# A change to a kernel

A Trainium2 kernel in Tile for eight cores. Each change is traced through the code before it is run; then its result is given, and at the end why.

## The inputs

From the reference program:

~~~python
kernel_name = 'mk_xattn_seq_d1_seqx_r8_24beea'
~~~

The reference program's inputs, by name, type and shape, before any split over the cores:

~~~text
x: bfloat16 [4, 256, 160]
ctx_2048: bfloat16 [4, 1601, 256]
fside_S_0: bfloat16 [256]
L0_xattn_W_q: bfloat16 [160, 160]
L0_xattn_W_k: bfloat16 [256, 160]
L0_xattn_W_v: bfloat16 [256, 160]
L0_xattn_W_k_ip: bfloat16 [256, 160]
L0_xattn_W_v_ip: bfloat16 [256, 160]
L0_xattn_W_out: bfloat16 [160, 160]
L0_xattn_b_out: bfloat16 [160]
~~~

## The kernel

This version passes the check below.

~~~python
import numpy as np
import concourse.bass as bass
import concourse.tile as tile
from concourse import mybir
BF = mybir.dt.bfloat16
F32 = mybir.dt.float32
AF = mybir.ActivationFunctionType
OP = mybir.AluOpType
AX = mybir.AxisListType
NG, NJ = 5, 3
W = 280
UW = 269
SCALE = 8.0 ** -0.5
LN_SCALE = float(2.0 ** 20)
LIMIT = 60.0
def input_shard_spec():
    b = ("core_a", "core_b")
    return {"x": (b, "hbm", None), "ctx_2048": (b, None, None), "fside_S_0": ("hbm",)}
def kernel(tc, ins, outs):
    nc = tc.nc
    out = outs[0]
    x, ctx, fs = ins["x"], ins["ctx_2048"], ins["fside_S_0"]
    wq, wk, wv = ins["L0_xattn_W_q"], ins["L0_xattn_W_k"], ins["L0_xattn_W_v"]
    wki, wvi = ins["L0_xattn_W_k_ip"], ins["L0_xattn_W_v_ip"]
    wo, bo = ins["L0_xattn_W_out"], ins["L0_xattn_b_out"]
    from contextlib import ExitStack
    with ExitStack() as es:
        sb = es.enter_context(tc.tile_pool(name="sb", bufs=1))
        wk_pool = es.enter_context(tc.tile_pool(name="wkp", bufs=2))
        ps = es.enter_context(tc.tile_pool(name="ps", bufs=1, space=bass.MemoryType.PSUM))
        vcopy, acopy, pcopy = nc.vector.tensor_copy, nc.scalar.copy, nc.gpsimd.tensor_copy
        def bank(shape, dt=F32, name="bk", tag="ub"):
            return ps.tile(shape, dt, name=name, tag=tag, bufs=2)
        EC = [sb.tile([128, 12, W], BF, name=f"EC{c}") for c in range(4)]
        main = ctx[0, 0:1536, :].rearrange("(p c) e -> p c e", c=12)
        eye = sb.tile([128, 128], BF, name="eye")
        m16 = sb.tile([128, 4, 4], F32, name="m16")
        maskt = sb.tile([128, 4], F32, name="maskt")
        MK = sb.tile([128, 4, 128], BF, name="MK")
        xt = sb.tile([128, 160], BF, name="xt")
        WQ = sb.tile([80, 2, 160], BF, name="WQ")
        WK = sb.tile([128, 2, 160], BF, name="WK")
        WVI = sb.tile([128, 2, 164], BF, name="WVI")
        WKI = sb.tile([128, 2, 160], BF, name="WKI")
        WVP = sb.tile([128, 2, 160], BF, name="WVP")
        WW = sb.tile([48, 5, 160], BF, name="WW")
        fsb = sb.tile([128, 1], BF, name="fsb")
        bob = sb.tile([1, 160], BF, name="bob")
        tl = sb.tile([65, 256], BF, name="tl")
        ET5 = sb.tile([128, 2, 5, W], BF, name="ET5")
        warm = sb.tile([128, 512], BF, name="warm")
        ones = sb.tile([128, 128], BF, name="ones")
        one1 = sb.tile([1, 64], BF, name="one1")
        ET_ = mybir.EngineType
        order = es.enter_context(ExitStack())
        order.enter_context(tc.manual_schedule(engines={ET_.PE, ET_.Activation, ET_.DVE, ET_.Pool}))
        nc.scalar.preload_act_table_set("natural_log_exp_and_others")
        nc.vector.memset(warm[:], 0.0)
        nc.vector.memset(eye[:], 1.0)
        nc.vector.memset(m16[:], 1.0)
        nc.gpsimd.affine_select(eye[:], eye[:], [[-1, 128]], OP.is_equal, 0.0, base=0, channel_multiplier=1)
        nc.gpsimd.affine_select(m16[:], m16[:], [[-8, 4], [-32, 4]], OP.is_ge, 0.0, base=0, channel_multiplier=1)
        nc.gpsimd.affine_select(m16[:], m16[:], [[8, 4], [32, 4]], OP.is_ge, 0.0, base=7, channel_multiplier=-1)
        nc.vector.tensor_reduce(maskt[:], m16[:], AX.X, OP.add)
        vcopy(MK[:], maskt[:].unsqueeze(2).to_broadcast([128, 4, 128]))
        nc.sync.dma_start(out=EC[0][:, 0:4, 8:264], in_=main[:, 0:4, :])
        nc.scalar.dma_start(out=xt[:], in_=x[0, :, :])
        nc.gpsimd.dma_start(out=tl[:], in_=ctx[0, 1536:1601, :])
        nc.sync.dma_start(out=WQ[:], in_=wq[:, :].rearrange("(p a) c -> p a c", a=2))
        nc.scalar.dma_start(out=WK[:], in_=wk[:, :].rearrange("(p a) c -> p a c", a=2))
        nc.sync.dma_start(out=EC[0][:, 4:8, 8:264], in_=main[:, 4:8, :])
        nc.scalar.dma_start(out=WVI[:, :, 0:160], in_=wv[:, :].rearrange("(p a) c -> p a c", a=2))
        nc.sync.dma_start(out=EC[0][:, 8:12, 8:264], in_=main[:, 8:12, :])
        nc.sync.dma_start(out=fsb[:], in_=fs[:].rearrange("(p a) -> p a", a=1))
        nc.sync.dma_start(out=bob[:], in_=bo[:].rearrange("(a c) -> a c", a=1))
        nc.sync.dma_start(out=WKI[:], in_=wki[:, :].rearrange("(p a) c -> p a c", a=2))
        nc.sync.dma_start(out=WVP[:], in_=wvi[:, :].rearrange("(p a) c -> p a c", a=2))
        nc.sync.dma_start(out=WW[0:32, :, :], in_=wo[:, :].rearrange("(g p) o -> p g o", p=32))
        nc.sync.dma_start(out=EC[1][:, :, 8:264], in_=main[:, :, :])
        for j in range(4):
            for hf in range(2):
                nc.sync.dma_start(out=ET5[32 * j:32 * j + 32, hf, :, 8:264],
                                  in_=ctx[0, 1536 + 32 * hf:1568 + 32 * hf, :].unsqueeze(1).to_broadcast([32, 5, 256]))
        nc.sync.dma_start(out=EC[2][:, :, 8:264], in_=main[:, :, :])
        nc.sync.dma_start(out=EC[3][:, :, 8:264], in_=main[:, :, :])
        for c in range(4):
            nc.gpsimd.memset(EC[c][:, :, 264:265], 1.0)
        nc.gpsimd.memset(ET5[:, :, :, 264:265], 1.0)
        nc.gpsimd.memset(ones[:], 4.0)
        nc.gpsimd.memset(one1[:], 1.0)
        lnb = sb.tile([128, 2], F32, name="lnb")
        nc.gpsimd.memset(lnb[:, 0:1], 1e-30)
        nc.gpsimd.memset(lnb[:, 1:2], float(0.5 * np.log(LN_SCALE)))
        def rsqrt(ap):
            nc.scalar.activation(ap, ap, AF.Ln, scale=LN_SCALE, bias=lnb[:, 0:1])
            nc.scalar.activation(ap, ap, AF.Exp, scale=-0.5, bias=lnb[:, 1:2])
        wps = bank([128, 512], F32, "wps", "ua")
        def warmup(k, n):
            for _ in range(k):
                nc.tensor.matmul(wps[:, 0:n], warm[:, 0:128], warm[:, 0:n], start=True, stop=True)
        xT = sb.tile([80, 2, 128], BF, name="xT")
        QR = sb.tile([128, 5, 128], BF, name="QR")
        QB = [sb.tile([128, 4, 128], BF, name=f"QB_{g}") for g in range(NG)]
        ETs = [sb.tile([128, 2, 4, 128], BF, name=f"ET_{s}") for s in range(NJ)]
        KG = sb.tile([128, NG, NJ, 128], BF, name="KG")
        VT = sb.tile([128, 12, 164], BF, name="VT")
        def qgroups(lo, hi, q_ps):
            for g in range(lo, hi):
                for a in range(2):
                    for r in range(4):
                        nc.tensor.matmul(q_ps[32 * r:32 * r + 32, g - lo, :], WQ[:, a, 32 * g:32 * g + 32], xT[:, a, :],
                                         start=(a == 0), stop=(a == 1), tile_position=(0, 32 * r), skip_group_check=True)
            return lambda: vcopy(QR[:, lo:hi, :], q_ps)
        def qmask(g):
            nc.vector.tensor_tensor(QB[g][:], QR[:, g, :].unsqueeze(1).to_broadcast([128, 4, 128]), MK[:], OP.mult)
        def transposes(s, tps, engs, halves=(0, 1)):
            for eh in halves:
                for c in range(4):
                    nc.tensor.transpose(tps[eh][:, c, :], EC[0][:, 4 * s + c, 8:264].rearrange("p (e a) -> p a e", a=2)[:, eh, :], eye[:])
            for eh in halves:
                if engs[eh]:
                    engs[eh](ETs[s][:, eh], tps[eh])
        def kproj(s, g0, g1, copy, tag):
            kp = bank([128, g1 - g0, 128], F32, "kp", tag)
            for g in range(g0, g1):
                for eh in range(2):
                    for r in range(4):
                        nc.tensor.matmul(kp[32 * r:32 * r + 32, g - g0, :], WK[:, eh, 32 * g:32 * g + 32],
                                         ETs[s][:, eh, r, :], start=(eh == 0), stop=(eh == 1),
                                         tile_position=(0, 32 * r), skip_group_check=True)
            return lambda: copy(KG[:, g0:g1, s, :], kp[:])
        def slots(e, c0, c1):
            ap = EC[e][:, c0:c1, :]
            return bass.AP(tensor=ap.tensor, offset=ap.offset, ap=[ap.ap[0], [W, c1 - c0], [UW, 2], [1, 8]])
        def vproj(c0, tag):
            vp = bank([128, 2, 164], F32, "vp", tag)
            for i in range(2):
                c = c0 + i
                for eh in range(2):
                    nc.tensor.matmul(vp[:, i, :], ETs[c // 4][:, eh, c % 4, :], WVI[:, eh, :],
                                     start=(eh == 0), stop=(eh == 1))
            def evac():
                vcopy(VT[:, c0:c0 + 2, :], vp[:])
                fill_v(0, 0, c0, c0 + 2)
                fill_ip(0, c0, c0 + 2)
            return evac
        def fill_v(g, pr, c0=0, c1=12):
            h = 4 * g + 2 * pr
            pcopy(slots(2 * (g % 2) + pr, c0, c1),
                  VT[:, c0:c1, 8 * h:8 * h + 16].rearrange("p c (k d) -> p c k d", k=2))
        def fill_ip(c, c0=0, c1=12):
            pcopy(EC[c][:, c0:c1, 265:269], VT[:, c0:c1, 160:164])
        PT, PTT, UB = {}, {}, {}
        def scores(g, s):
            sc = ps.tile([128, 4, 512], F32, name="sc", tag="sc", bufs=1)
            for r in range(4):
                nc.tensor.matmul(sc[:, r, :], KG[32 * r:32 * r + 32, g, s, :],
                                 QB[g][32 * r:32 * r + 32].rearrange("p h s -> p (h s)"),
                                 start=True, stop=True, tile_position=(32 * r, 0))
            pt = wk_pool.tile([128, 4, 4, 128], BF, name="pt", tag="pt", bufs=7)
            nc.scalar.activation(pt[:].rearrange("p r h s -> p r (h s)"), sc[:], AF.Exp, scale=SCALE)
            PT[g, s] = pt
        def ubank(g, j):
            if (g, j) in UB:
                return UB[g, j], False
            UB[g, j] = bank([128, 512], F32, f"ub{j}", "ua" if j < 2 else "ub")
            return UB[g, j], True
        def umain(g, s, heads, stop=False):
            for j in heads:
                ub, first = ubank(g, j)
                e = EC[2 * (g % 2) + j // 2]
                o = 0 if j % 2 == 0 else 8
                for c in range(4):
                    nc.tensor.matmul(ub[:, 0:UW], PT[g, s][:, c, j, :], e[:, 4 * s + c, o:o + UW],
                                     start=(first and c == 0), stop=(stop and c == 3))
        def utail(g, heads, stops=()):
            first = {j: ubank(g, j)[1] for j in heads}
            for hf in range(2):
                n = 32 if hf == 0 else 29
                u = 2 * g + hf
                for j in heads:
                    o = 0 if j % 2 == 0 else 8
                    nc.tensor.matmul(UB[g, j][:, 0:UW], PTT["t"][32 * j:32 * j + n, u // 4, u % 4, :],
                                     ET5[32 * j:32 * j + n, hf, g, o:o + UW],
                                     start=first[j] and hf == 0, stop=j in stops and hf == 1, tile_position=(32 * j, 0))
        warmup(5, 512)
        tp0 = [bank([128, 4, 128], BF, "tp0")[:] for _ in range(2)]
        transposes(0, tp0, (vcopy, None), (0,))
        xT_ps = bank([80, 2, 128], BF, "xT_ps", "ua")
        for a in range(2):
            nc.tensor.transpose(xT_ps[:, a, :], xt[:].rearrange("p (c a) -> p a c", a=2)[:, a, :], eye[:])
        acopy(xT[:], xT_ps[:])
        transposes(0, tp0, (None, vcopy), (1,))
        qgroups(0, 1, bank([128, 1, 128], F32, "q0", "ua")[:])()
        kproj(0, 0, 2, acopy, "ub")()
        qmask(0)
        tt = bank([128, 2, 66], BF, "tt", "ua")
        for eh in range(2):
            nc.tensor.transpose(tt[:, eh, 0:65], tl[:].rearrange("p (e a) -> p a e", a=2)[:, eh, :], eye[0:65, 0:65])
        ETT = sb.tile([128, 2, 65], BF, name="ETT")
        vcopy(ETT[:], tt[:, :, 0:65])
        vcopy(WVI[:, :, 160:164], ETT[:, :, 61:65])
        tp1 = bank([128, 2, 4, 128], BF, "tp1")
        transposes(1, [tp1[:, 0], tp1[:, 1]], (vcopy, vcopy))
        scores(0, 0)
        ev = vproj(0, "ua"), vproj(2, "ua")
        ev[0]()
        kproj(1, 0, 2, vcopy, "ub")()
        ev[1]()
        tp2 = bank([128, 2, 4, 128], BF, "tp2")
        transposes(2, [tp2[:, 0], tp2[:, 1]], (vcopy, vcopy))
        qq = qgroups(1, 5, bank([128, 4, 128], F32, "q_ps")[:])
        qq()
        scores(0, 1)
        umain(0, 0, (0, 1))
        kproj(2, 0, 2, vcopy, "ub")()
        qmask(1)
        ev = vproj(4, "ub"), vproj(6, "ub")
        ev[0](), ev[1]()
        scores(0, 2)
        KTS = sb.tile([128, 5, 64], BF, name="KTS")
        KTB = sb.tile([128, 10, 4, 32], BF, name="KTB")
        VTT = sb.tile([128, 2, 160], BF, name="VTT")
        kt_ps = bank([128, 5, 64], F32, "kt_ps")
        for g in range(NG):
            for eh in range(2):
                for r in range(4):
                    nc.tensor.matmul(kt_ps[32 * r:32 * r + 32, g, :], WK[:, eh, 32 * g:32 * g + 32],
                                     ETT[:, eh, 0:64], start=(eh == 0), stop=(eh == 1),
                                     tile_position=(0, 32 * r), skip_group_check=True)
        vcopy(KTS[:], kt_ps[:])
        nc.vector.tensor_tensor(KTB[:], KTS[:].rearrange("p g (h t) -> p (g h) t", h=2).unsqueeze(2).to_broadcast([128, 10, 4, 32]),
                                MK[:, :, 0:32].unsqueeze(1).to_broadcast([128, 10, 4, 32]), OP.mult)
        umain(0, 1, (0, 1))
        ev = vproj(8, "ub"), vproj(10, "ub")
        ev[0](), ev[1]()
        fill_v(0, 1)
        fill_ip(1)
        scores(1, 0)
        vt_ps = bank([128, 2, 164], F32, "vt_ps")
        for hf in range(2):
            for eh in range(2):
                for k in range(4):
                    nc.tensor.matmul(vt_ps[32 * k:32 * k + 32, hf, :], ETT[:, eh, 32 * hf:32 * hf + 32], WVI[:, eh, :],
                                     start=(eh == 0), stop=(eh == 1), tile_position=(0, 32 * k), skip_group_check=True)
        vcopy(VTT[:], vt_ps[:, :, 0:160])
        vcopy(ET5[:, :, :, 265:269], vt_ps[:, :, 160:164].unsqueeze(2).to_broadcast([128, 2, 5, 4]))
        for j in range(4):
            o = 269 * (j % 2)
            pcopy(ET5[32 * j:32 * j + 32, :, :, o:o + 8],
                  VTT[32 * j:32 * j + 32].rearrange("p h (g q) -> p h g q", g=5)[:, :, :, 8 * j:8 * j + 8])
        kproj(0, 2, 5, vcopy, "ub")()
        umain(0, 2, (0, 1))
        kproj(1, 2, 5, vcopy, "ub")()
        def tails():
            sc = ps.tile([128, 4, 512], F32, name="sc", tag="sc", bufs=1)
            for u in range(10):
                r = u % 4
                nc.tensor.matmul(sc[:, r, 128 * (u // 4):128 * (u // 4) + 128],
                                 KTB[32 * r:32 * r + 32, u].rearrange("p j t -> p (j t)"),
                                 QR[32 * r:32 * r + 32, u // 2, :],
                                 start=True, stop=True, tile_position=(32 * r, 0))
            ptt = sb.tile([128, 3, 4, 128], BF, name="ptt")
            nc.scalar.activation(ptt[:, 0:2].rearrange("p a r s -> p r a s"),
                                 sc[:, :, 0:256].rearrange("p r (a s) -> p r a s", a=2), AF.Exp, scale=SCALE)
            nc.scalar.activation(ptt[:, 2, 0:2], sc[:, 0:2, 256:384], AF.Exp, scale=SCALE)
            PTT["t"] = ptt
        KB = sb.tile([32, 10, 4, 4], BF, name="KB")
        SIP = sb.tile([128, 5, 4, 4], F32, name="SIP")
        Y = sb.tile([128, 5, 48], BF, name="Y")
        ipn = sb.tile([128, 4], F32, name="ipn")
        sq = sb.tile([128, 2, 4], BF, name="sq")
        nc.gpsimd.tensor_tensor(sq[:], ETT[:, :, 61:65], ETT[:, :, 61:65], OP.mult)
        fsf = sb.tile([128, 1], F32, name="fsf")
        ipb = []
        def ip_setup1():
            b = bank([128, 512], F32, "ips")
            ipb.append(b)
            ki = b[0:32, 0:40].rearrange("p (u n) -> p u n", n=4)
            for w, t in ((0, WKI), (1, WVP)):
                for g in range(NG):
                    for eh in range(2):
                        nc.tensor.matmul(ki[:, 5 * w + g, :], t[:, eh, 32 * g:32 * g + 32], ETT[:, eh, 61:65],
                                         start=(eh == 0), stop=(eh == 1), skip_group_check=True)
            for eh in range(2):
                nc.tensor.matmul(b[:, 48:52], ones[:], sq[:, eh, :], start=(eh == 0), stop=(eh == 1),
                                 skip_group_check=True)
            nc.vector.tensor_tensor(KB[:], ki.unsqueeze(2).to_broadcast([32, 10, 4, 4]),
                                    maskt[0:32].unsqueeze(1).unsqueeze(3).to_broadcast([32, 10, 4, 4]), OP.mult)
            nc.vector.tensor_scalar(ipn[:], b[:, 48:52], 4e-24, None, OP.max)
            vcopy(fsf[:], fsb[:])
        def ip_setup2():
            (b,) = ipb
            sip = b[:, 64:144]
            for g in range(NG):
                nc.tensor.matmul(sip[:, 16 * g:16 * g + 16], QR[0:32, g, :], KB[:, g].rearrange("p j n -> p (j n)"),
                                 start=True, stop=True, skip_group_check=True)
            nc.vector.tensor_scalar(SIP[:].rearrange("p g j n -> p (g j n)"), sip, SCALE, None, OP.mult)
        def vo_setup():
            b, b2 = bank([128, 512], F32, "vo"), bank([128, 512], F32, "vo2")
            vw = [b[32:48, 160:480].rearrange("p (g o) -> p g o", o=160),
                  b2[32:48, 0:480].rearrange("p (g o) -> p g o", o=160)]
            for q in range(NG):
                nc.tensor.matmul(vw[q // 2][:, q, :] if q < 2 else vw[1][:, q - 2, :],
                                 KB[:, 5 + q].rearrange("p j n -> p (j n)"), WW[0:32, q, :],
                                 start=True, stop=True, tile_position=(0, 32), skip_group_check=True)
            vcopy(WW[32:48, 0:2, :], vw[0])
            vcopy(WW[32:48, 2:5, :], vw[1])
        kmx = sb.tile([128, 5], F32, name="kmx")
        ktm = sb.tile([128, 5], F32, name="ktm")
        qmx = sb.tile([128, 5], F32, name="qmx")
        zz = sb.tile([128, 5, 16], BF, name="zz")
        flag = sb.tile([1, 1], mybir.dt.int32, name="flag")
        def kbound(g0, g1):
            nc.vector.tensor_reduce(kmx[:, g0:g1], KG[:, g0:g1].rearrange("p g s t -> p g (s t)"), AX.X, OP.max,
                                    apply_absolute_value=True)
        def qbound():
            nc.vector.tensor_reduce(ktm[:], KTS[:], AX.X, OP.max, apply_absolute_value=True)
            nc.vector.tensor_reduce(qmx[:], QR[:], AX.X, OP.max, apply_absolute_value=True)
        def bound():
            nc.vector.tensor_tensor(kmx[:], kmx[:], ktm[:], OP.max)
            nc.vector.tensor_tensor(kmx[:], kmx[:], qmx[:], OP.mult)
            nc.vector.tensor_tensor(zz[:], kmx[:].unsqueeze(2).to_broadcast([128, 5, 16]),
                                    m16[:].rearrange("p j r -> p (j r)").unsqueeze(1).to_broadcast([128, 5, 16]), OP.mult)
        def bound2():
            bd = bank([1, 80], F32, "bd", "ub")
            nc.tensor.matmul(bd[:], ones[:, 0:1], zz[:].rearrange("p g n -> p (g n)"), start=True, stop=True)
            bm = sb.tile([1, 1], F32, name="bm")
            nc.vector.tensor_reduce(bm[:], bd[:], AX.X, OP.max)
            nc.vector.tensor_scalar(flag[:], bm[:], 4.0 * LIMIT / SCALE, None, OP.is_gt)
        US = {}
        def ucopy(g, pr):
            if pr == 0:
                US[g] = wk_pool.tile([128, 2, 1064], F32, name="us", tag="us", bufs=2)
            for j in (2 * pr, 2 * pr + 1):
                b = (j % 2) * UW
                vcopy(US[g][:, pr, b:b + UW], UB[g, j][:, 0:UW])
        def finalize(g, lo=0, hi=2):
            n = hi - lo
            us = US[g]
            junk = wk_pool.tile([128, 256], F32, name="junk", tag="junk", bufs=2)
            mid = us[:, lo:hi, 264:264 + 522].rearrange("p a (b k) -> p a b k", k=261)
            zv = mid[:, :, :, 0]
            ipv = mid[:, :, :, 1:5]
            vv = us[:, lo:hi, 0:1060].rearrange("p a (b k) -> p a b k", k=530)[:, :, :, 0:8]
            rz = wk_pool.tile([128, n, 2], F32, name="rz", tag="rz")
            nc.vector.reciprocal(rz[:], zv)
            nsq = wk_pool.tile([128, n, 2], F32, name="nsq", tag="nsq")
            f = wk_pool.tile([128, n, 2], F32, name="f", tag="f")
            fu = wk_pool.tile([128, 2 * n, 4], F32, name="fu", tag="fu")
            mx = wk_pool.tile([128, 2 * n], F32, name="mx", tag="mx")
            zi = wk_pool.tile([128, 2 * n], F32, name="zi", tag="zi")
            f4 = fu[:].rearrange("p (a b) n -> p a b n", a=n)
            for j in range(2 * lo, 2 * hi):
                e0 = 8 if j % 2 == 0 else UW
                a, b = j // 2 - lo, j % 2
                ev = us[:, j // 2, e0:e0 + 256]
                nc.vector.scalar_tensor_tensor(junk[:], ev, rz[:, a, b:b + 1], ev, OP.mult, OP.mult,
                                               accum_out=nsq[:, a, b:b + 1])
            nc.vector.tensor_tensor(f[:], nsq[:], rz[:], OP.mult)
            nc.vector.tensor_tensor(Y[:, g, 16 * lo:16 * hi].rearrange("p (a b d) -> p a b d", a=n, b=2), vv,
                                    rz[:].unsqueeze(3).to_broadcast([128, n, 2, 8]), OP.mult)
            nc.vector.tensor_tensor(f4, ipv, ipn[:].unsqueeze(1).unsqueeze(1).to_broadcast([128, n, 2, 4]), OP.mult)
            yield
            rsqrt(f[:])
            nc.vector.scalar_tensor_tensor(f[:], f[:], 1e12, rz[:], OP.min, OP.mult)
            nc.vector.tensor_tensor(f4, f4, f[:].unsqueeze(3).to_broadcast([128, n, 2, 4]), OP.mult)
            nc.vector.tensor_tensor(fu[:], fu[:], SIP[:, g, 2 * lo:2 * hi], OP.add)
            nc.vector.tensor_reduce(mx[:], fu[:], AX.X, OP.max)
            nc.vector.tensor_tensor(fu[:], fu[:], mx[:].unsqueeze(2).to_broadcast([128, 2 * n, 4]), OP.subtract)
            yield
            nc.scalar.activation(fu[:], fu[:], AF.Exp)
            nc.vector.tensor_reduce(zi[:], fu[:], AX.X, OP.add)
            nc.vector.reciprocal(zi[:], zi[:])
            nc.vector.tensor_scalar(zi[:], zi[:], fsf[:], None, OP.mult)
            nc.vector.tensor_tensor(Y[:, g, 32 + 8 * lo:32 + 8 * hi].rearrange("p (h n) -> p h n", h=2 * n), fu[:],
                                    zi[:].unsqueeze(2).to_broadcast([128, 2 * n, 4]), OP.mult)
            yield
        def finalize_last(g, j, ub=None, e0=0, zc=256, vs=None):
            if ub is None:
                ub = UB[g, j]
                e0, zc, vc = (8, 264, 0) if j % 2 == 0 else (0, 256, 261)
                vs = ub[:, vc:vc + 8]
            junk = wk_pool.tile([128, 256], F32, name="junkl", tag="junkl")
            st = wk_pool.tile([128, 8], F32, name="st", tag="st", bufs=4)
            nsq, rz, f, nm, zi = (st[:, i:i + 1] for i in range(5))
            w = wk_pool.tile([128, 4], F32, name="wl", tag="wl", bufs=4)
            fu = wk_pool.tile([128, 4], F32, name="ful", tag="ful", bufs=4)
            nc.vector.reciprocal(rz, ub[:, zc:zc + 1])
            nc.scalar.activation(junk[:], ub[:, e0:e0 + 256], AF.Square, scale=rz, accum_out=nsq)
            nc.vector.scalar_tensor_tensor(w[:], ub[:, zc + 1:zc + 5], rz, ipn[:], OP.mult, OP.mult)
            nc.vector.tensor_scalar(Y[:, g, 8 * j:8 * j + 8], vs, rz, None, OP.mult)
            rsqrt(nsq)
            nc.vector.tensor_scalar(f, nsq, 1e12, None, OP.min)
            nc.vector.scalar_tensor_tensor(fu[:], w[:], f, SIP[:, g, j, :], OP.mult, OP.add)
            nc.vector.tensor_reduce(nm, fu[:], AX.X, OP.max, negate=True)
            nc.scalar.activation(fu[:], fu[:], AF.Exp, bias=nm, accum_out=zi)
            nc.vector.reciprocal(zi, zi)
            nc.vector.tensor_scalar(Y[:, g, 32 + 4 * j:36 + 4 * j], fu[:], zi, fsf[:], OP.mult, OP.mult)
        A, B = (0, 1), (2, 3)
        tails()
        kproj(2, 2, 5, vcopy, "ub")()
        umain(0, 0, B)
        scores(1, 1)
        utail(0, A, A)
        umain(0, 1, B)
        umain(0, 2, B)
        ucopy(0, 0)
        for e in (2, 3):
            fill_ip(e)
            fill_v(1, e - 2)
        fill_v(2, 0)
        qmask(2)
        scores(1, 2)
        utail(0, B, B)
        ucopy(0, 1)
        fill_v(2, 1)
        for g in range(1, NG - 1):
            umain(g, 0, A)
            if g == 1:
                ip_setup1()
            if g == 2:
                vo_setup()
            if g == 3:
                bound2()
            scores(g + 1, 0)
            if g == 1:
                rsqrt(ipn[:])
            umain(g, 1, A)
            if g == 1:
                ip_setup2()
            fz = finalize(g - 1)
            next(fz)
            if g + 2 < NG:
                qmask(g + 2)
            if g == 1:
                kbound(0, 2)
                kbound(2, 4)
            if g == 2:
                kbound(4, 5)
                qbound()
                bound()
            umain(g, 0, B)
            scores(g + 1, 1)
            utail(g, A + B)
            umain(g, 1, B)
            umain(g, 2, A, True)
            ucopy(g, 0)
            next(fz)
            if g + 2 < NG:
                fill_v(g + 2, 0)
            scores(g + 1, 2)
            umain(g, 2, B, True)
            ucopy(g, 1)
            if g + 2 < NG:
                fill_v(g + 2, 1)
            next(fz)
        order.close()
        g = NG - 1
        umain(g, 0, A)
        for _ in finalize(g - 1):
            pass
        umain(g, 1, A)
        utail(g, A + B)
        umain(g, 2, A, True)
        ucopy(g, 0)
        for s in range(NJ):
            umain(g, s, (2,), s == 2)
        for _ in finalize(g, 0, 1):
            pass
        finalize_last(g, 2)
        for s in range(NJ):
            umain(g, s, (3,), s == 2)
        finalize_last(g, 3)
        fin = ps.tile([128, 4, 512], F32, name="fin", tag="sc", bufs=1)
        yT = sb.tile([48, 5, 128], BF, name="yT")
        yT_ps = fin[0:48, 0, 0:320].bitcast(BF).rearrange("p (g s) -> p g s", g=5)
        o_ps = [fin[0:64, 2, 0:160], bank([64, 160], F32, "o1", "ua")[:]]
        yT2 = fin[0:48, 1, 0:64].bitcast(BF)
        def osum(k, q, **kw):
            nc.tensor.matmul(o_ps[k], yT[:, q, :].rearrange("p (i k) -> p k i", k=2)[:, k, :], WW[:, q, :], **kw)
        for q in range(NG - 1):
            nc.tensor.transpose(yT_ps[:, q, :], Y[:, q, :], eye[:])
        vcopy(yT[:, 0:4], yT_ps[:, 0:4])
        for k in range(2):
            nc.tensor.matmul(o_ps[k], eye[:].rearrange("p (i k) -> p k i", k=2)[:, k, :], xt[:], start=True, stop=False)
            nc.tensor.matmul(o_ps[k], one1[:], bob[:], start=False, stop=False)
        for k in range(2):
            for q in range(NG - 1):
                osum(k, q, start=False, stop=False)
        nc.tensor.transpose(yT2, Y[:, g, :], eye[:])
        vcopy(yT[:, g, :], yT2)
        mine = sb.tile([64, 2, 160], BF, name="mine")
        for k in range(2):
            osum(k, g, start=False, stop=True)
        for k in range(2):
            (vcopy, acopy)[k](mine[:, k, :], o_ps[k])
        big = nc.values_load(flag[0:1, 0:1], min_val=0, max_val=1)
        with tc.If(big > 0, preferred_fallthrough_block=False):
            P = sb.tile([128, 4, 416], BF, name="P")
            PF = sb.tile([128, 14, 128], BF, name="PF")
            for h in range(20):
                g, j = h // 4, h % 4
                sc = ps.tile([128, 4, 512], F32, name="scf", tag="sc", bufs=1)
                for r in range(4):
                    qh = QB[g][32 * r:32 * r + 32, j, :]
                    nc.tensor.matmul(sc[:, r, 0:384], qh, KG[32 * r:32 * r + 32, g].rearrange("p s t -> p (s t)"),
                                     start=True, stop=True, tile_position=(32 * r, 0))
                    if r < 2:
                        nc.tensor.matmul(sc[:, r, 384:416], qh, KTS[32 * r:32 * r + 32, g, 32 * r:32 * r + 32],
                                         start=True, stop=True, tile_position=(32 * r, 0), skip_group_check=True)
                mx = wk_pool.tile([128, 6], F32, name="mxf", tag="mxf")
                nc.vector.tensor_reduce(mx[:, 0:4], sc[:, :, 0:384], AX.X, OP.max)
                nc.vector.tensor_reduce(mx[:, 4:5], sc[:, 0, 384:416], AX.X, OP.max)
                nc.vector.tensor_reduce(mx[:, 5:6], sc[:, 1, 384:413], AX.X, OP.max)
                nm = wk_pool.tile([128, 1], F32, name="nmf", tag="nmf")
                nc.vector.tensor_reduce(nm[:], mx[:], AX.X, OP.max, negate=True)
                nc.vector.tensor_scalar(nm[:], nm[:], SCALE, None, OP.mult)
                nc.scalar.activation(P[:, :, 0:384], sc[:, :, 0:384], AF.Exp, scale=SCALE, bias=nm[:])
                nc.scalar.activation(P[:, 0:2, 384:413], sc[:, 0:2, 384:413], AF.Exp, scale=SCALE, bias=nm[:])
                nc.scalar.activation(P[:, 0:1, 413:416], sc[:, 0:1, 413:416], AF.Exp, scale=SCALE, bias=nm[:])
                if h == 0:
                    nc.vector.memset(P[:, 1, 413:416], 0.0)
                pp = ps.tile([128, 4, 1024], BF, name="pp", tag="sc", bufs=1)
                for c in range(14):
                    if c < 12:
                        nc.tensor.transpose(pp[:, c // 4, 128 * (c % 4):128 * (c % 4) + 128],
                                            P[:, c % 4, 128 * (c // 4):128 * (c // 4) + 128], eye[:])
                    else:
                        nc.tensor.transpose(pp[0:32, 3, 128 * (c - 12):128 * (c - 12) + 128], P[:, c - 12, 384:416], eye[:])
                vcopy(PF[:, 0:12, :].rearrange("p (b c) s -> p b (c s)", b=3), pp[:, 0:3, 0:512])
                vcopy(PF[0:32, 12:14, :].rearrange("p c s -> p (c s)"), pp[0:32, 3, 0:256])
                ue = bank([128, 512], F32, "ue", "ua")
                uv = bank([128, 512], F32, "uv", "ub")
                for c in range(14):
                    n = 128 if c < 12 else 32 if c == 12 else 29
                    lhs = PF[0:n, c, :]
                    re = EC[0][:, c, 8:269] if c < 12 else ET5[0:n, c - 12, 0, 8:269]
                    rv = VT[:, c, 8 * h:8 * h + 8] if c < 12 else VTT[0:n, c - 12, 8 * h:8 * h + 8]
                    nc.tensor.matmul(ue[:, 0:261], lhs, re, start=(c == 0), stop=(c == 13))
                    nc.tensor.matmul(uv[:, 0:8], lhs, rv, start=(c == 0), stop=(c == 13))
                finalize_last(g, j, ue, vs=uv[:, 0:8])
            for g in range(NG):
                yp = bank([48, 128], BF, "yp", "ub")
                nc.tensor.transpose(yp[:], Y[:, g, :], eye[:])
                vcopy(yT[:, g, :], yp[:])
            for k in range(2):
                ok = bank([64, 160], F32, "ok", "ua")
                nc.tensor.matmul(ok[:], eye[:].rearrange("p (i k) -> p k i", k=2)[:, k, :], xt[:], start=True, stop=False)
                nc.tensor.matmul(ok[:], one1[:], bob[:], start=False, stop=False)
                for g in range(NG):
                    nc.tensor.matmul(ok[:], yT[:, g, :].rearrange("p (i k) -> p k i", k=2)[:, k, :], WW[:, g, :],
                                     start=False, stop=(g == NG - 1))
                vcopy(mine[:, k, :], ok[:])
        every = sb.tile([64, 8, 320], BF, name="every")
        with tc.collective(replica_groups=[list(range(8))], shared_outs=[every[:]], sems=1) as cc:
            (recv,) = cc.sems
            cc.remote_dma_broadcast_einops(every[:], mine[:].rearrange("p k o -> p (k o)"), remote_sem=recv,
                                           repeat="R p f -> S p R f")
            cc.wait_inc(recv, 16, acquire=[every[:]])
        nc.sync.dma_start(out=out[:, :, :].rearrange("b (h i k) o -> i (b h) (k o)", h=2, k=2), in_=every[:])
~~~

## The check

Each version is built for the chip and then run in the instruction-level simulator with its race detector on. The run must end, and the outputs must be finite and agree with the reference within bounds. A version can fail by a data race, a semaphore race, a deadlock, NaN or inf, wrong values, a read of memory that it has not written, or a refusal by the build. The simulator fills memory that was never written with NaN and refuses most reads of bytes that still belong to an earlier tile. Tile gives a tile its slot at its first write; tiles of one tag take their slots in the order in which the code first writes them, while other ready work may be reordered; a deadlock over slots is found when the kernel is built.

## Change 1, to the kernel above

~~~diff
--- before.py
+++ after.py
@@ -2,6 +2,7 @@
 import concourse.bass as bass
 import concourse.tile as tile
 from concourse import mybir
+from concourse.libnrt import PhysicalAddress, get_dma_mask_from_physical, logical_to_physical_core_id
 BF = mybir.dt.bfloat16
 F32 = mybir.dt.float32
 AF = mybir.ActivationFunctionType
@@ -555,7 +556,14 @@
         every = sb.tile([64, 8, 320], BF, name="every")
         with tc.collective(replica_groups=[list(range(8))], shared_outs=[every[:]], sems=1) as cc:
             (recv,) = cc.sems
-            cc.remote_dma_broadcast_einops(every[:], mine[:].rearrange("p k o -> p (k o)"), remote_sem=recv,
-                                           repeat="R p f -> S p R f")
-            cc.wait_inc(recv, 16, acquire=[every[:]])
+            for arm in tc.SwitchCoreId([ET_.Pool]):
+                rank = arm.logical % 8
+                root = logical_to_physical_core_id(arm.logical - rank, arm.node_id_4, trn_type="TRN2")
+                pa = PhysicalAddress.from_phys(root, node_id=arm.node_id_4)
+                cc.remote_dma(every[:, rank, :], mine[:].rearrange("p k o -> p (k o)"), remote_sem=recv,
+                              pid=pa.pnc, routing_id=pa.rid, dma_engine_mask=get_dma_mask_from_physical(arm.pa.phys, root))
+                if rank == 0:
+                    cc.wait_inc(recv, sum(bin(get_dma_mask_from_physical(
+                        logical_to_physical_core_id(arm.logical + r, arm.node_id_4, trn_type="TRN2"), root)).count("1")
+                        for r in range(8)), acquire=[every[:]])
         nc.sync.dma_start(out=out[:, :, :].rearrange("b (h i k) o -> i (b h) (k o)", h=2, k=2), in_=every[:])
~~~

### Trace

1. The diff, hunk by hunk.
   - Hunk 1 imports `PhysicalAddress`, `get_dma_mask_from_physical` and `logical_to_physical_core_id`. It touches no memory.
   - Hunk 2 removes `cc.remote_dma_broadcast_einops(every[:], ...)` with its pattern `"R p f -> S p R f"`, and the unconditional `cc.wait_inc(recv, 16, acquire=[every[:]])`.
   - Hunk 2 adds a Pool switch over core ids. Each arm sends `mine` to `every[:, rank, :]` at a root core, with an engine mask, and increments `recv`. Only the arm with `rank == 0` waits.
   - The tile `every` [64, 8, 320] BF, the tile `mine` [64, 2, 160] BF and the final store are unchanged. No pool tag, PSUM bank or compute line changes.

2. Names and memory. `ET_` is bound to `mybir.EngineType` near the top, so `tc.SwitchCoreId([ET_.Pool])` resolves. `rank`, `root` and `pa` are assigned in each arm before use. `big` and `mine` come from the earlier code. Is each operand reachable by DMA? `mine` and `every` both come from `sb`, which is SBUF, and no operand lies in PSUM. No new tile is allocated, so space does not change.

3. Shapes. The source is `mine[:].rearrange("p k o -> p (k o)")`, which is [64, 320]. The destination `every[:, rank, :]` is [64, 320] with a partition pitch of 8*320 elements. For rank 0 it covers elements 0..319 of each row, for rank 3 it covers 960..1279, and for rank 7 it covers 2240..2559. The row ends at 2560. The eight slices are disjoint and fill the tile, and each moves bf16 to bf16. Dim 0 carries the partitions on both sides, which satisfies the partition rule.

4. Target of each send. For logical core 0, `rank` = 0 and the root is logical 0. For logical 3, `rank` = 3 and the root is 3 - 3 = 0. For logical 7 the root is again 0. If the group sits at 8..15, logical 11 gives rank 3 and root 8. Every arm therefore addresses the physical core of its own group's logical rank 0. `pid=pa.pnc` and `routing_id=pa.rid` come from that root and `arm.node_id_4`. No arm targets ranks 1..7.

5. Semaphore count at the root. The wait expects the sum over r = 0..7 of the number of bits in the mask from sender r to the root. Each sender passes `get_dma_mask_from_physical(arm.pa.phys, root)`. On rank 0, `arm.logical + r` runs over the eight logical ids of the group, so the argument matches each sender's own physical id. If one set engine bit means one increment, the target equals what arrives. The old constant 16 over eight senders was 2 per sender, a figure of the broadcast form. The new sum is computed from masks and need not be 16. Whether `remote_dma` increments once per engine bit is not printed. The Trainium skill's page on DMA says that each participating engine's last write descriptor adds one, which agrees with this sum.

6. Can the single wait at the root pass early? It asks for the full total, not a partial one. All eight sends go to one semaphore, but no earlier wait uses an intermediate value. The skill's warning about a shared semaphore concerns a smaller threshold filled by a later DMA. Here the total is reached only after every engine of every sender has landed. No second wait or visible clear competes for `recv`, so a semaphore race does not follow from these lines.

7. Could a missing wait leave the cores blocked? Ranks 1..7 send and leave their arms. Rank 0 sends, then waits for eight sends whose sources do not depend on it. There is no cycle. The readiness handling inside `tc.collective` is not printed, and both forms use the same collective context.

8. Source of the send. `mine[:, 0]` is written by `vcopy` and `mine[:, 1]` by `acopy`, and possibly again in the `tc.If` block by `vcopy(mine[:, k, :], ok[:])`. The remote DMA takes `mine` as its input after those writes, so Tile records the read-after-write dependency. No later line writes `mine`, so a send still in flight cannot pick up changed bytes.

9. Readers of `every`. The final line is outside the switch and outside any test of rank:
   `nc.sync.dma_start(out=out[...].rearrange(...), in_=every[:])`.
   It runs on all eight cores and reads all 64 x 8 x 320 elements. On rank 0 the bytes come from the eight sends, and the wait with `acquire=[every[:]]` precedes the store.

10. Who writes `every` on rank 3? No memset and no copy touches it, and the broadcast that delivered R = 0..7 to each S is gone. Step 4 shows that all eight sends go to rank 0, rank 3's own included. Its local `every[:, 3, :]` is therefore also empty. Rank 7 and rank 1 are in the same position.

11. Does `shared_outs=[every[:]]` close that? It declares the tile as a collective output for dependency purposes, but it moves no bytes. Step 10's bytes stay as they were at the start. `every` has its own name in `sb` with bufs=1, and no other tile of that tag has held its slot. The stated simulator fills such memory with NaN, so the sync DMA on ranks 1..7 copies NaN into `out`.

12. Could `out` be a single tensor where rank 0 repairs the others? The previous version had all eight cores write the whole of `out` with nothing ordering one core's store against another's, and it passes a race detector. That points to an `out` per core. If it were shared, the new stores of differing contents would collide. Whether the comparison reads only core 0's copy is not shown. If it did, the gather alone would suffice for that comparison.

13. Weighing. Routing, slices and semaphore total hold together, and rank 0's output should be right. The certain fault on every schedule is on ranks 1..7: an unconditional store of an `every` that nothing has written. The likely first sign is NaN in those cores' outputs. A simulator refusal of the unwritten read comes second. A pass remains possible only if those outputs are not examined.

Verdict before the run: it produces NaN or inf (chance of passing: 35 in 100).

### Result

The version read memory that it had not written, or went out of bounds.

~~~text
concourse.bass_interp.WorkerFailure: Worker process crashed during simulation: 2 (exit code 1), 8 (exit code 1)
Worker 2 raised RuntimeError: Attempt to read data for sbuf tensor every_2896 (id: 245) accessed memory that's uninitialized
(The other workers' errors are in this exception's `raised`, and on stderr.)
~~~

## Why change 1 failed

Another version passed the same check. Against the failing version:

~~~diff
--- before.py
+++ after.py
@@ -399,6 +399,7 @@
             nc.vector.reciprocal(zi, zi)
             nc.vector.tensor_scalar(Y[:, g, 32 + 4 * j:36 + 4 * j], fu[:], zi, fsf[:], OP.mult, OP.mult)
         A, B = (0, 1), (2, 3)
+        every = sb.tile([64, 8, 320], BF, name="every")
         tails()
         kproj(2, 2, 5, vcopy, "ub")()
         umain(0, 0, B)
@@ -438,6 +439,7 @@
                 kbound(0, 2)
                 kbound(2, 4)
             if g == 2:
+                nc.gpsimd.memset(every[:], 0.0)
                 kbound(4, 5)
                 qbound()
                 bound()
@@ -553,7 +555,6 @@
                     nc.tensor.matmul(ok[:], yT[:, g, :].rearrange("p (i k) -> p k i", k=2)[:, k, :], WW[:, g, :],
                                      start=False, stop=(g == NG - 1))
                 vcopy(mine[:, k, :], ok[:])
-        every = sb.tile([64, 8, 320], BF, name="every")
         with tc.collective(replica_groups=[list(range(8))], shared_outs=[every[:]], sems=1) as cc:
             (recv,) = cc.sems
             for arm in tc.SwitchCoreId([ET_.Pool]):
~~~

The message reports a read of `every` bytes that nothing had written. The broadcast used to fill the tile on all eight cores. After the change each arm sends to `every[:, rank, :]` on `root`, logical rank 0 of the group, so ranks 1 to 7 receive nothing. The store `nc.sync.dma_start(out=..., in_=every[:])` stands outside the switch and runs on every core. On ranks 1 to 7 it reads 64 x 8 x 320 elements without a writer, and the simulator refuses it. Worker 2 is likely such a rank; the text does not map workers to ranks. The deciding rule, that every SBUF byte a `dma_start` reads must have been written, is the checker's, shown by the message.

The repair allocates `every` before `tails()`, runs `nc.gpsimd.memset(every[:], 0.0)` once at `g == 2`, and drops the late allocation. The memset alone gives the seven ranks a writer. It silences the refusal: those ranks now store zeros, not the result. Since that version passes, their output is evidently not needed to be right.

On a chip (not run), ranks 1 to 7 would likely store leftover SBUF bytes to an output whose zeros were accepted, and the root's eight slices would still be filled. Only the checker objects.

The trace in hindsight. The cause was reached, but the predicted first sign was not what the run gave. Step 10 decided it: no writer on ranks 1 to 7.

False: step 11, "copies NaN into `out`", and step 13, "The likely first sign is NaN": the read itself is refused first. Step 1, "Only the arm with `rank == 0` waits", and step 7, "then waits for eight sends": `cc.wait_inc` executes nothing there. The later store waits, and the join pads the other arms to the root's total.

Step 5 rested on a guess of one increment per engine bit; the passing version keeps that sum. Step 12 left open which outputs count: the passing version stores zeros on seven ranks and is accepted. Whether `out` is separate per core remains an inference.

To carry over. When a broadcast becomes a gather to one core, check every unconditional reader of the destination on the other cores for a local writer. `shared_outs` and an announced count write no bytes.
